# Last attention stage: the probability-share DMAs are split between two issuing queues, and the vector engine's per-batch step order is rearranged

A Trainium2 kernel in raw Bass, reviewed for correctness before it was run.

## The reference

~~~python
import numpy as np
import jax
import jax.numpy as jnp
def _softmax(x, axis=-1):
    return jax.nn.softmax(x, axis=axis)
def _gelu(x):
    return jax.nn.gelu(x, approximate=True)
def _silu(x):
    return jax.nn.silu(x)
def _sigmoid(x):
    return jax.nn.sigmoid(x)
def _layernorm(x, axis=-1, eps=1e-05):
    m = jnp.mean(x, axis=axis, keepdims=True)
    v = jnp.var(x, axis=axis, keepdims=True)
    return (x - m) / jnp.sqrt(v + eps)
def _scatter_add(tgt, idx, src, axis=0):
    return tgt.at[idx].add(src)
def _segment_sum(src, seg, n):
    return jax.ops.segment_sum(src, seg, n)
kernel_name = 'mk_conv_seq_d4_conv_nchw512_r2_53d69e'
def setup_inputs(seed: int=0):
    np.random.seed(seed)
    _w = jnp.asarray
    def _rec_inputs():
        import jax
        import jax.numpy as jnp
        _gk = jax.random.key(seed)
        x = -0.0003929 + 0.9999 * jax.random.normal(jax.random.fold_in(_gk, 1), (8, 256, 32, 32), jnp.float32)
        return x
    x = _rec_inputs()
    def _L0_conv_setup():
        import jax, jax.numpy as jnp
        import numpy as np
        LATENT_CH = 32
        def conv1x1(x, w):
            gain = 1.0 / np.sqrt(w.shape[1])
            return jnp.einsum('bchw,oc->bohw', x, w * gain)
        def casual_attention(q, k, v):
            score = jnp.einsum('bcn,bcm->bnm', q, k)
            score = jax.nn.softmax(score, axis=-1)
            return jnp.einsum('bnm,bcm->bnc', score, v)
        key = jax.random.key(seed)
        ks = jax.random.split(key, 8)
        B, C, H, W = (8, 256, 32, 32)
        L, P = (LATENT_CH, 128)
        return {'feature_map': jax.random.normal(ks[0], (B, C, H, W), jnp.float32), 'concepts': jax.random.normal(ks[1], (P, L), jnp.float32), 'w_theta': jax.random.normal(ks[2], (L, C), jnp.float32), 'w_phi': jax.random.normal(ks[3], (L, C), jnp.float32), 'w_g': jax.random.normal(ks[4], (L, C), jnp.float32), 'w_o': jax.random.normal(ks[5], (C, L), jnp.float32), 'gamma_sa': jnp.float32(0.1), 'gamma_moca': jnp.float32(0.1)}
    _L0_conv_all = _L0_conv_setup()
    _L0_conv_in = {k: v for k, v in _L0_conv_all.items() if k in ('concepts', 'w_theta', 'w_phi', 'w_g', 'w_o', 'gamma_sa', 'gamma_moca')}
    del _L0_conv_all
    def _L1_conv_setup():
        import jax, jax.numpy as jnp
        import numpy as np
        key = jax.random.key(seed)
        ks = jax.random.split(key, 5)
        B, C, H, W = (16, 256, 32, 32)
        K = 10
        return {'x': jax.random.normal(ks[0], (B, C, H, W), dtype=jnp.float32), 'conv_w': jax.random.normal(ks[1], (K, C), dtype=jnp.float32) * (1.0 / np.sqrt(C)), 'conv_b': jax.random.normal(ks[2], (K,), dtype=jnp.float32) * 0.01, 'lin1_w': jax.random.normal(ks[3], (4 * K, K), dtype=jnp.float32) * (1.0 / np.sqrt(K)), 'lin2_w': jax.random.normal(ks[4], (K, 4 * K), dtype=jnp.float32) * (1.0 / np.sqrt(4 * K)), 'gamma': jnp.ones((1,), dtype=jnp.float32)}
    _L1_conv_all = _L1_conv_setup()
    _L1_conv_in = {k: v for k, v in _L1_conv_all.items() if k in ('conv_w', 'conv_b', 'lin1_w', 'lin2_w', 'gamma')}
    del _L1_conv_all
    def _L2_conv_setup():
        import jax, jax.numpy as jnp
        import numpy as np
        N_GROUPS = 32
        N_HEADS = 8
        EPS = 1e-05
        def group_norm(x, scale, bias):
            B, C, T = x.shape
            xg = x.reshape(B, N_GROUPS, C // N_GROUPS, T).astype(jnp.float32)
            mean = xg.mean(axis=(2, 3), keepdims=True)
            var = xg.var(axis=(2, 3), keepdims=True)
            xn = ((xg - mean) * jax.lax.rsqrt(var + EPS)).reshape(B, C, T)
            return (xn * scale[None, :, None] + bias[None, :, None]).astype(x.dtype)
        key = jax.random.key(seed)
        ks = jax.random.split(key, 5)
        B, C, H, W = (8, 256, 32, 32)
        x = jax.random.normal(ks[0], (B, C, H, W), dtype=jnp.float32)
        gn_scale = jnp.ones((C,), dtype=jnp.float32)
        gn_bias = jnp.zeros((C,), dtype=jnp.float32)
        w_qkv = jax.random.normal(ks[1], (3 * C, C), dtype=jnp.float32) * C ** (-0.5)
        b_qkv = jax.random.normal(ks[2], (3 * C,), dtype=jnp.float32) * 0.02
        w_proj = jax.random.normal(ks[3], (C, C), dtype=jnp.float32) * C ** (-0.5)
        b_proj = jax.random.normal(ks[4], (C,), dtype=jnp.float32) * 0.02
        return {'x': x, 'gn_scale': gn_scale, 'gn_bias': gn_bias, 'w_qkv': w_qkv, 'b_qkv': b_qkv, 'w_proj': w_proj, 'b_proj': b_proj}
    _L2_conv_all = _L2_conv_setup()
    _L2_conv_in = {k: v for k, v in _L2_conv_all.items() if k in ('gn_scale', 'gn_bias', 'w_qkv', 'b_qkv', 'w_proj', 'b_proj')}
    del _L2_conv_all
    def _L3_conv_setup():
        import jax, jax.numpy as jnp
        import numpy as np
        NUM_HEADS = 8
        GROUPS = 32
        EPS = 1e-05
        key = jax.random.key(seed)
        k1, k2, k3 = jax.random.split(key, 3)
        B, C, H, W = (16, 256, 32, 32)
        x = jax.random.normal(k1, (B, C, H, W), dtype=jnp.float32)
        scale = C ** (-0.5)
        return {'x': x, 'norm_w': jnp.ones((C,), jnp.float32), 'norm_b': jnp.zeros((C,), jnp.float32), 'qkv_w': jax.random.normal(k2, (3 * C, C), dtype=jnp.float32) * scale, 'qkv_b': jnp.zeros((3 * C,), jnp.float32), 'proj_w': jax.random.normal(k3, (C, C), dtype=jnp.float32) * scale, 'proj_b': jnp.zeros((C,), jnp.float32)}
    _L3_conv_all = _L3_conv_setup()
    _L3_conv_in = {k: v for k, v in _L3_conv_all.items() if k in ('norm_w', 'norm_b', 'qkv_w', 'qkv_b', 'proj_w', 'proj_b')}
    del _L3_conv_all
    return {'x': x, 'L0_conv_concepts': _L0_conv_in['concepts'], 'L0_conv_w_theta': _L0_conv_in['w_theta'], 'L0_conv_w_phi': _L0_conv_in['w_phi'], 'L0_conv_w_g': _L0_conv_in['w_g'], 'L0_conv_w_o': _L0_conv_in['w_o'], 'L0_conv_gamma_sa': _L0_conv_in['gamma_sa'], 'L0_conv_gamma_moca': _L0_conv_in['gamma_moca'], 'L1_conv_conv_w': _L1_conv_in['conv_w'], 'L1_conv_conv_b': _L1_conv_in['conv_b'], 'L1_conv_lin1_w': _L1_conv_in['lin1_w'], 'L1_conv_lin2_w': _L1_conv_in['lin2_w'], 'L1_conv_gamma': _L1_conv_in['gamma'], 'L2_conv_gn_scale': _L2_conv_in['gn_scale'], 'L2_conv_gn_bias': _L2_conv_in['gn_bias'], 'L2_conv_w_qkv': _L2_conv_in['w_qkv'], 'L2_conv_b_qkv': _L2_conv_in['b_qkv'], 'L2_conv_w_proj': _L2_conv_in['w_proj'], 'L2_conv_b_proj': _L2_conv_in['b_proj'], 'L3_conv_norm_w': _L3_conv_in['norm_w'], 'L3_conv_norm_b': _L3_conv_in['norm_b'], 'L3_conv_qkv_w': _L3_conv_in['qkv_w'], 'L3_conv_qkv_b': _L3_conv_in['qkv_b'], 'L3_conv_proj_w': _L3_conv_in['proj_w'], 'L3_conv_proj_b': _L3_conv_in['proj_b']}
def reference(x, L0_conv_concepts, L0_conv_w_theta, L0_conv_w_phi, L0_conv_w_g, L0_conv_w_o, L0_conv_gamma_sa, L0_conv_gamma_moca, L1_conv_conv_w, L1_conv_conv_b, L1_conv_lin1_w, L1_conv_lin2_w, L1_conv_gamma, L2_conv_gn_scale, L2_conv_gn_bias, L2_conv_w_qkv, L2_conv_b_qkv, L2_conv_w_proj, L2_conv_b_proj, L3_conv_norm_w, L3_conv_norm_b, L3_conv_qkv_w, L3_conv_qkv_b, L3_conv_proj_w, L3_conv_proj_b):
    import jax
    import jax.numpy as jnp
    def _L0_conv_ref(feature_map, concepts, w_theta, w_phi, w_g, w_o, gamma_sa, gamma_moca):
        import jax, jax.numpy as jnp
        import numpy as np
        LATENT_CH = 32
        def conv1x1(x, w):
            gain = 1.0 / np.sqrt(w.shape[1])
            return jnp.einsum('bchw,oc->bohw', x, w * gain)
        def casual_attention(q, k, v):
            score = jnp.einsum('bcn,bcm->bnm', q, k)
            score = jax.nn.softmax(score, axis=-1)
            return jnp.einsum('bnm,bcm->bnc', score, v)
        B, C, H, W = feature_map.shape
        L = LATENT_CH
        HW = H * W
        th = conv1x1(feature_map, w_theta).reshape(B, L, HW)
        ph = conv1x1(feature_map, w_phi).reshape(B, L, HW)
        g = conv1x1(feature_map, w_g).reshape(B, L, HW)
        lat = casual_attention(th, ph, g).reshape(B, L, H, W)
        sa_out = gamma_sa * conv1x1(lat, w_o) + feature_map
        enc = conv1x1(sa_out, w_theta).reshape(B, L, HW)
        phi_c = concepts.T[None]
        phi_c = jnp.broadcast_to(phi_c, (B, L, concepts.shape[0]))
        lat2 = casual_attention(enc, phi_c, phi_c).reshape(B, L, H, W)
        out = gamma_moca * conv1x1(lat2, w_o) + sa_out
        return out
    def _L1_conv_ref(x, conv_w, conv_b, lin1_w, lin2_w, gamma):
        import jax, jax.numpy as jnp
        import numpy as np
        out_map = jnp.einsum('bchw,kc->bkhw', x, conv_w) + conv_b[None, :, None, None]
        prob = jax.lax.stop_gradient(out_map)
        wgt = jax.lax.stop_gradient(conv_w)
        norm_map = jnp.linalg.norm(prob, axis=1)
        norm_wgt = jnp.linalg.norm(wgt, axis=1)
        prob = prob / norm_wgt[None, :, None, None] / norm_map[:, None, :, :]
        pooled = prob.mean(axis=(2, 3))
        h = jax.nn.relu(pooled @ lin1_w.T)
        ratio = jax.nn.sigmoid(h @ lin2_w.T)
        out = jnp.einsum('bkhw,kc,bk->bchw', prob, wgt, ratio)
        return gamma[0] * out + x
    def _L2_conv_ref(x, gn_scale, gn_bias, w_qkv, b_qkv, w_proj, b_proj):
        import jax, jax.numpy as jnp
        import numpy as np
        N_GROUPS = 32
        N_HEADS = 8
        EPS = 1e-05
        def group_norm(x, scale, bias):
            B, C, T = x.shape
            xg = x.reshape(B, N_GROUPS, C // N_GROUPS, T).astype(jnp.float32)
            mean = xg.mean(axis=(2, 3), keepdims=True)
            var = xg.var(axis=(2, 3), keepdims=True)
            xn = ((xg - mean) * jax.lax.rsqrt(var + EPS)).reshape(B, C, T)
            return (xn * scale[None, :, None] + bias[None, :, None]).astype(x.dtype)
        B, C, H, W = x.shape
        T = H * W
        x2 = x.reshape(B, C, T)
        xn = group_norm(x2, gn_scale, gn_bias)
        qkv = jnp.einsum('oc,bct->bot', w_qkv, xn) + b_qkv[None, :, None]
        ch = C // N_HEADS
        qkv = qkv.reshape(B * N_HEADS, 3 * ch, T)
        q, k, v = (qkv[:, :ch], qkv[:, ch:2 * ch], qkv[:, 2 * ch:])
        scale = ch ** (-0.25)
        weight = jnp.einsum('bct,bcs->bts', q * scale, k * scale)
        weight = jax.nn.softmax(weight.astype(jnp.float32), axis=-1).astype(weight.dtype)
        a = jnp.einsum('bts,bcs->bct', weight, v)
        h = a.reshape(B, C, T)
        h = jnp.einsum('oc,bct->bot', w_proj, h) + b_proj[None, :, None]
        return (x2 + h).reshape(B, C, H, W)
    def _L3_conv_ref(x, norm_w, norm_b, qkv_w, qkv_b, proj_w, proj_b):
        import jax, jax.numpy as jnp
        import numpy as np
        NUM_HEADS = 8
        GROUPS = 32
        EPS = 1e-05
        B, C, H, W = x.shape
        N = H * W
        nh = NUM_HEADS
        hd = C // nh
        xg = x.reshape(B, GROUPS, C // GROUPS, N)
        mu = xg.mean(axis=(2, 3), keepdims=True)
        var = xg.var(axis=(2, 3), keepdims=True)
        h = ((xg - mu) * jax.lax.rsqrt(var + EPS)).reshape(B, C, N)
        h = h * norm_w[None, :, None] + norm_b[None, :, None]
        h = h.transpose(0, 2, 1)
        qkv = (h @ qkv_w.T + qkv_b).reshape(B, N, 3, nh, hd)
        q, k, v = (qkv[:, :, 0], qkv[:, :, 1], qkv[:, :, 2])
        attn = jnp.einsum('bnhd,bngd->bnhg', q, k) * hd ** (-0.5)
        attn = jax.nn.softmax(attn, axis=-1)
        o = jnp.einsum('bnhg,bngd->bnhd', attn, v).reshape(B, N, C)
        o = o @ proj_w.T + proj_b
        return x + o.transpose(0, 2, 1).reshape(B, C, H, W)
    def _gn(v, G=32, eps=1e-05):
        B_, C_, H_, W_ = v.shape
        g = v.reshape(B_, G, C_ // G, H_, W_)
        m = jnp.mean(g, axis=(2, 3, 4), keepdims=True)
        s = jnp.var(g, axis=(2, 3, 4), keepdims=True)
        return ((g - m) / jnp.sqrt(s + eps)).reshape(v.shape)
    def _ln_c(v, eps=1e-06):
        m = jnp.mean(v, axis=1, keepdims=True)
        s = jnp.var(v, axis=1, keepdims=True)
        return (v - m) / jnp.sqrt(s + eps)
    def _ln_t(v, eps=1e-05):
        m = jnp.mean(v, axis=-1, keepdims=True)
        s = jnp.var(v, axis=-1, keepdims=True)
        return (v - m) / jnp.sqrt(s + eps)
    def _to_tokens(v):
        B_, C_, H_, W_ = v.shape
        return v.reshape(B_, C_, H_ * W_).transpose(0, 2, 1)
    def _from_tokens(t, like):
        B_, C_, H_, W_ = like.shape
        return t.transpose(0, 2, 1).reshape(B_, C_, H_, W_)
    x = _L0_conv_ref(x, L0_conv_concepts, L0_conv_w_theta, L0_conv_w_phi, L0_conv_w_g, L0_conv_w_o, L0_conv_gamma_sa, L0_conv_gamma_moca)
    x = _L1_conv_ref(x, L1_conv_conv_w, L1_conv_conv_b, L1_conv_lin1_w, L1_conv_lin2_w, L1_conv_gamma)
    x = _L2_conv_ref(x, L2_conv_gn_scale, L2_conv_gn_bias, L2_conv_w_qkv, L2_conv_b_qkv, L2_conv_w_proj, L2_conv_b_proj)
    x = _L3_conv_ref(x, L3_conv_norm_w, L3_conv_norm_b, L3_conv_qkv_w, L3_conv_qkv_b, L3_conv_proj_w, L3_conv_proj_b)
    return x
_drawn_inputs = setup_inputs
def setup_inputs(seed=0):
    import zlib
    import numpy as np
    out = dict(_drawn_inputs(seed))
    spreads = {'L2_conv_gn_scale': (1.0, 0.2),
     'L2_conv_gn_bias': (0.0, 0.1),
     'L3_conv_norm_w': (1.0, 0.2),
     'L3_conv_norm_b': (0.0, 0.1),
     'L3_conv_qkv_b': (0.0, 0.1),
     'L3_conv_proj_b': (0.0, 0.1)}
    factors = {'L1_conv_conv_b': 37.052, 'L1_conv_lin1_w': 31.683, 'L1_conv_lin2_w': 31.539}
    for name, (base, spread) in spreads.items():
        noise = np.random.default_rng([zlib.crc32(name.encode()), seed]).standard_normal(out[name].shape)
        drawn = base * np.exp(spread * noise) if base else spread * noise
        out[name] = jnp.asarray(drawn.astype(out[name].dtype))
    for name, factor in factors.items():
        out[name] = (out[name] * factor).astype(out[name].dtype)
    return out
~~~

## The kernel before

This version passed the check below.

Parts that the change does not touch are left out, as marked.

~~~python
from contextlib import ExitStack
import concourse.bass as bass
from concourse import mybir
B, C, N, P = 8, 256, 1024, 128
CT = C // P
HALF = 512
MT = N // P
D = 32
H = P // D
K = 10
STEPS = 2 * MT
EXPS = H * STEPS
SLOTS = 7
TILES_HALF = MT // 2
POOL_TILES = (0, 1, 2, 3, 4, 5, 6)
POOL_SUMS = len(POOL_TILES) - 1
SUM_AT = 1
INVERT_AT = 3
RETURN_AT = 4
SPREAD_AT = 6
NHEAD = C // D
EPS = 1e-5
QK_COLS = CT * 2 * 2 * P
V_COLS = CT * C
P_COLS = CT * C
W3_COLS = CT * 3 * C
PAIRS = 8
TOK = 8
QUARTER = N // 4
UNITS = 8
POOL_HEADS = 7
FRONT_UNITS = ((0,), (1,), (2,), (3,), (4,), (5, 6), (7,), ())
class Tally:
    def __init__(self):
        self.k = 0
    def add(self, n=1):
        self.k += n
        return self.k
    def now(self):
        return self.k
class Ring:
    def __init__(self):
        self.free, self.step = list(range(SLOTS)), []
    def place(self):
        if self.step:
            return self.step.pop(0)
        self.free.append(self.free.pop(0))
        return self.free[-1]
    def skip(self, n):
        for _ in range(n):
# ... lines 51 to 55 left out
    def begin(self, jobs, single):
        held = []
        def take():
            if not self.free:
                self.free.append(held.pop(0))
            self.step.append(self.free.pop(0))
            return self.step[-1]
        for _ in range(H):
            held.append(take())
# ... lines 65 to 69 left out
def places(job, single):
    if job[0] == "v":
        return 2 if single else 1
    return {"max": 2, "late": 2, "stats": 0, "negate": 0, "apply": 0, "reread": 0, "concepts": 4, "softmax": 0, "turn": 4,
            "classes": 2, "norms": 2, "pool": 0, "regate": 0, "write": 4}.get(job[0], 1)
def wait(eng, sem, value):
    if value > 0:
        eng.wait_ge(sem, value)
QK_ORDER = ((1, 0), (0, 0), (1, 1), (0, 1))
def maxima(half):
    return [("max", half, n) for n in range(4 * TILES_HALF)]
def window_jobs(post=False, nxt=True, gn=False, ahead=0, trail=True, single=False, side=()):
    jobs = [[] for _ in range(STEPS)]
# ... lines 83 to 110 left out
    for step, stage in side:
        jobs[step].append(stage)
    return [job + waves for job, waves in zip(jobs, late)]
AFTER = [("reread", 0), ("encode", 0), ("concepts", 0), ("softmax", 0), ("encode", 1), ("turn", 0), ("mix", 0),
         ("concepts", 1), ("softmax", 1), ("turn", 1), ("mix", 1), ("reread", 1), ("classes",), ("norms",),
         ("pool",), ("hidden",), ("gates",), ("regate",)]
WRITES = [("write", _n) for _n in range(2 * CT)]
AFTER_AT = (3, 3, 4, 5, 5, 6, 7, 7, 8, 9, 10, 10, 11, 12, 13, 13, 14, 15)
START = [("v", 0)] + maxima(0)[:8] + [("v", 1)] + maxima(0)[8:] + [("negate", 0), ("flip", 0), ("weights",)]
ENTRY = ([(1, ("apply",))] + list(zip((2, 3, 5, 7, 8, 10, 11, 12), (("front", _n) for _n in range(UNITS))))
         + [(MT + 1, ("stats", 0, 2)), (MT + 3, ("stats", 1, 2)), (MT + 5, ("gn", 0, 2)), (MT + 7, ("gn", 1, 2))])
def after_jobs():
    jobs = window_jobs(nxt=False, side=[(3, ("spread", -1))] + list(zip(AFTER_AT, AFTER)))
    jobs[SPREAD_AT].remove(("spread", -1))
    return jobs
def first_jobs():
    tiles = maxima(0)
# ... lines 128 to 135 left out
    jobs[("write", 1)] = [("flip", 0)]
    return jobs
def program(nc, x, w_l0, w_o, w_o_t, concepts, concepts_t, gammas, conv_w, conv_wt, conv_b, lin1_t, lin2_t,
            qk_pack, v_pack, p_pack, w3_pack, b3_row, p3_pack, masks, consts, out):
    f32, f32r, bf16 = mybir.dt.float32, mybir.dt.float32r, mybir.dt.bfloat16
    ALU, ACT, AX = mybir.AluOpType, mybir.ActivationFunctionType, mybir.AxisListType
# ... lines 142 to 144 left out
    with ctx:
        def sb(name, shape, dt=f32):
            return ctx.enter_context(nc.sbuf_tensor(name, shape, dt))
        def sem(name):
            return ctx.enter_context(nc.semaphore(name))
        X = sb("X", [P, B, CT, N])
        HI = [sb(f"HI{i}", [P, 2, N], f32r) for i in range(2)]
        LO = [sb(f"LO{i}", [P, 2, N], f32r) for i in range(2)]
        NMR = sb("NMR", [P, 2, HALF], f32r)
        ONER = sb("ONER", [P, P], f32r)
        WRK = sb("WRK", [P, 2, 2 * N])
        LB = sb("LB", [P, P + C], f32r)
        VT = [sb(f"VT{i}", [P, MT, P]) for i in range(2)]
        PR = sb("PR", [P, 8, 2 * HALF])
        ACC = sb("ACC", [P, 2, 2 * HALF])
        OHU = [sb(f"OHU{i}", [P, 2, HALF]) for i in range(2)]
        OH = [[OHU[i][:, h, :] for h in range(2)] for i in range(2)]
        RC = sb("RC", [P, HALF])
        R16 = sb("R16", [P, HALF // D])
        MX = sb("MX", [P, H, TILES_HALF, 2])
        NMX = sb("NMX", [P, H, D], f32r)
        ONES = sb("ONES", [P, P])
        XIN, XRES, XN = X[:, 0], X[:, 1], X[:, 2]
        WREG = X[:, 3].rearrange("p t n -> p (t n)")
        WREG2 = X[:, 4].rearrange("p t n -> p (t n)")
        WREG3 = X[:, 6].rearrange("p t n -> p (t n)")
        WQK_ALL = WREG[:, 0:QK_COLS + 8]
        WQK = WQK_ALL[:, 0:QK_COLS].rearrange("p (t u w c) -> p t u w c", t=CT, u=2, w=2)
        BQK = WQK_ALL[:, QK_COLS:QK_COLS + 4].rearrange("p (u w) -> p u w", u=2)
        GNS = WQK_ALL[:, QK_COLS + 4:QK_COLS + 6]
        GNB = WQK_ALL[:, QK_COLS + 6:QK_COLS + 8]
        V_AT = QK_COLS + P
        WV_ALL = WREG[:, V_AT:V_AT + V_COLS + C]
        WV = WV_ALL[:, 0:V_COLS].rearrange("p (t c) -> p t c", t=CT)
        BV = WV_ALL[:, V_COLS:V_COLS + C]
        WP_ALL = WREG2[:, 0:P_COLS + CT]
        WP = WP_ALL[:, 0:P_COLS].rearrange("p (t c) -> p t c", t=CT)
        BP = WP_ALL[:, P_COLS:P_COLS + CT]
# ... lines 183 to 190 left out
        TWO = slice(3 * D, 3 * D + 2)
        B3 = WREG2[TWO, P_COLS + 8:P_COLS + 8 + C]
        MASKS = WREG2[0:TOK, P_COLS + 8 + C:P_COLS + 8 + C + P + 64]
        def exps(s, pair):
            return PR[:, (2 * s + pair) % 8, :]
        QD = [X[:, 3].rearrange("p t n -> p (t n)").rearrange("p (n h) -> p n h", h=NHEAD),
              X[:, 5].rearrange("p t n -> p (t n)").rearrange("p (n h) -> p n h", h=NHEAD)]
        KD = [WRK[:, 0].rearrange("p (g n) -> p g n", g=NHEAD),
              X[:, 7].rearrange("p t n -> p (t n)").rearrange("p (g n) -> p g n", g=NHEAD)]
        LOV = WRK[:, 1].rearrange("p (i c) -> p i c", c=C)
        VTV = [VT[n].rearrange("p m c -> p (m c)").rearrange("p (i c) -> p i c", c=C) for n in range(2)]
        VC = [[LOV[:, i, :] for i in range(MT)], [VTV[i // 4][:, i % 4, :] for i in range(MT)]]
        PV = [PR[:, 2 * n:2 * n + 2, :].rearrange("p a q -> p (a q)") for n in range(2)]
        M3 = sb("M3", [P, PAIRS * 4])
        R3 = sb("R3", [P, 2, PAIRS * 4])
        OT = ACC[:, :, :]
        MA = sb("MA", [TOK, P], bf16)
        MB = sb("MB", [TOK, HALF], bf16)
        ONE2 = LB[:, 0:P]
        BZ = LB[:, P:P + C]
        BN6 = sb("BN6", [P, CT, 2, 6])
        MV = sb("MV", [P, CT, 2])
        MG = sb("MG", [P, CT])
        DEV = sb("DEV", [P, CT])
        S2 = sb("S2", [P, CT])
        VE = sb("VE", [P, CT])
        RSTD = sb("RSTD", [P, CT])
        GA = sb("GA", [P, CT])
        GT = sb("GT", [P, CT])
        GB = sb("GB", [P, CT])
        MHALF = sb("MHALF", [P, CT])
        CST = sb("CST", [P, 4 * P + H + TILES_HALF])
        IDENT, GROUP, BLOCK, BMASK = (CST[:, 0:P], CST[:, P:2 * P], CST[:, 2 * P:3 * P], CST[:, 3 * P:3 * P + H])
        SPREAD = CST[:, 3 * P + H:4 * P + H]
        PICK = CST[:, 4 * P + H:4 * P + H + TILES_HALF]
        WL0 = sb("WL0", [P, CT, 3 * D])
        WO = sb("WO", [P, H, C])
        WOT = WO[:, 0, :]
        WON = sb("WON", [P, CT, D])
        GG = sb("GG", [P, 2, D])
        CON = sb("CON", [P, D])
        CONT = sb("CONT", [P, H, P])
        GAM = sb("GAM", [P, 3])
        CW = sb("CW", [P, C])
        CW3 = sb("CW3", [P, C])
        CWT = sb("CWT", [P, CT, D])
        CB = sb("CB", [P, 1])
        L1T = sb("L1T", [P, 4 * K])
        L2T = sb("L2T", [4 * K, D])
        ZB = sb("ZB", [P, P])
        RW = sb("RW", [P, 1])
        RWS = sb("RWS", [P, 1])
        WORK = [(WRK[:, 0], WRK[:, 1]),
                (PR[:, 0:2, :].rearrange("p a n -> p (a n)"), PR[:, 2:4, :].rearrange("p a n -> p (a n)"))]
        LATC = [OHU[g].rearrange("p h q -> p (h q)") for g in range(2)]
        LAT = [VT[g].rearrange("p t c -> p (t c)") for g in range(2)]
        ENC = sb("ENC", [P, HALF])
        E = [WORK[g][0].rearrange("p (j q) -> p j q", q=P) for g in range(2)]
        PT = [WORK[g][1].rearrange("p (j q) -> p j q", q=HALF) for g in range(2)]
        OM = [WORK[g][0][:, 0:N] for g in range(2)]
        SQ = [WORK[g][0][:, N:2 * N] for g in range(2)]
        NRM = [WORK[g][1][:, 0:N] for g in range(2)]
        NRI = [WORK[g][1][:, N:2 * N] for g in range(2)]
        LAT2 = NRM
        PRB = SQ
        CWR = [LATC[g][:, 0:C] for g in range(2)]
        CM4 = sb("CM4", [P, 4, H])
        CS = sb("CS", [P, 4 * H])
        CR = sb("CR", [P, 4 * H])
        POOLED = sb("POOLED", [P, 1])
        PM = sb("PM", [P, H])
        HID = sb("HID", [4 * K, H])
        ZE = sb("ZE", [P, 1])
        RG = sb("RG", [P, 1])
        S4 = ctx.enter_context(nc.psum_tensor("S4", [P, 4, HALF], f32))
        RB = ctx.enter_context(nc.psum_tensor("RB", [P, 2, HALF], f32))
        AV = ctx.enter_context(nc.psum_tensor("AV", [P, HALF], f32))
        SUM = ctx.enter_context(nc.psum_tensor("SUM", [P, HALF], f32))
        RING = [S4[:, n, :] for n in range(4)] + [RB[:, 0, :], RB[:, 1, :], SUM[:, :]]
        RING_SUM, RING_LAST = 6, 5
        FRONT = RB[:, 0, :]
        CP = [SUM[:, C * n:C * n + C].rearrange("p (r j g) -> p r j g", r=PAIRS, j=4) for n in range(2)]
        CPV = [SUM[:, C * n:C * n + (NHEAD - POOL_HEADS) * 4 * NHEAD].rearrange("p (h j g) -> p h j g", j=4, g=NHEAD)
# ... lines 274 to 277 left out
        SC = [WO[:, n, :].rearrange("p (r j g) -> p r j g", r=PAIRS, j=4) for n in range(2)]
        PTK = WO[:, 2:4, :].rearrange("p s (h j g) -> p s h j g", h=NHEAD, j=4)
# ... lines 280 to 328 left out
        e_done3 = sem("e_done3")
        p_ready3 = sem("p_ready3")
        p_in3 = [sem(f"p_in3{n}") for n in range(2)]
        pv_pool3 = sem("pv_pool3")
        pv_dve3 = sem("pv_dve3")
        p_kept3 = sem("p_kept3")
        o_ready3 = sem("o_ready3")
        tr_done3 = sem("tr_done3")
        ot_done3 = sem("ot_done3")
        block = ctx.enter_context(nc.Block())
        def iteration(i, window):
            u = 2 * i + 2
            last = isinstance(i, int) and i == B - 1
            first = isinstance(i, int) and i == 0
            window(u, 0, window_jobs(post=not first, gn=True, ahead=int(first), trail=not first), i)
            window(u + 1, 1, window_jobs(nxt=not last, ahead=0 if last else 2, side=ENTRY if last else ()), i)
        TILES = MT * B
        P_DMAS = PAIRS
        def tokens(n):
            i = n % MT
            first = QUARTER * (i % 4) + P * (i // 4)
            return slice(first, first + P)
        def super_tile(ap, st):
            return ap.rearrange("p (j u) -> p j u", u=QUARTER)[:, :, P * st:P * st + P]
        def xn3(b):
            return X[:, 0] if b % 2 else XN
        def quarters(ap):
            return ap.rearrange("p (j u) -> p j u", u=P)
        @block.sync
        def _(sp):
            def load(dst, src, s):
                sp.dma_start(dst, src).then_inc(s, 16)
            load(WL0[:, :, :], w_l0.rearrange("(t p) o -> p t o", p=P), w_first)
            for b in range(H):
                load(X[:, b], x_d[b], x_in[0])
            load(CST[:, :], consts, cst_in)
            load(GAM[:, :], gammas.broadcast_to([P, 3]), w_in)
            load(CON[:, :], concepts, w_in)
            sp.wait_ge(zeroed, 1)
            load(CWT[:, :, 0:K], conv_wt.rearrange("(t p) o -> p t o", p=P), w_in)
            load(L2T[:, 0:K], lin2_t, w_in)
            load(WON[:, :, :], w_o.rearrange("(t p) l -> p t l", p=P), w_in)
            for j in range(H):
                load(WOT[D * j:D * j + D, :], w_o_t, w_in)
                load(CONT[D * j:D * j + D, j, :], concepts_t, w_in)
                load(CW[D * j:D * j + K, :], conv_w, w_in)
                load(CB[D * j:D * j + K, :], conv_b, w_in)
                load(L1T[D * j:D * j + K, :], lin1_t, w_in)
            for b in range(H, B):
                load(X[:, b], x_d[b], x_in[1])
            for g in range(2):
                sp.wait_ge(x_final, g + 1)
                for b in range(H * g, H * g + H):
# ... lines 382 to 394 left out
                    load(P3_ALL, p3_pack, w3_in)
                    load(W3_ALL, w3_pack, w3_in)
                    load(B3, b3_row.broadcast_to([2, C]), masks_in)
                    load(MASKS, masks, masks_in)
                else:
                    wait(sp, y_ready, i)
                    load(out_d[i - 1], XRES, y_out)
                wait(sp, y_out, 16 * i)
                load(XRES, out_d[i], xres_in)
            for i in range(B):
                sp_iteration(i)
            def load_xres(b):
                for t in range(CT):
                    load(XRES3[b % 2][t], out_d[b, :, t], xres_in)
            def next_xin(b):
                if b == 1:
                    sp.wait_ge(xn_ready, CT * (B + 1))
                else:
                    sp.wait_ge(v_full3, MT * (b - 1))
                load(xn3(b), out_d[b], xin_in)
            def share(b, st):
                S = 2 * b + st
                sp.wait_ge(p_ready3, S + 1)
                if b > 0:
                    sp.wait_ge(pv_pool3, MT * (b - 1) + 4 * st + 4)
                    sp.wait_ge(p_kept3, 2 * (b - 1) + st + 1)
                for pair in range(PAIRS):
                    load(PTK[2 * TOK * pair:2 * TOK * pair + 2 * TOK, st].rearrange("t h j g -> t (h j g)"),
                         SC[st][:, pair].rearrange("p j g -> p (j g)"), p_in3[st])
            def store(b):
                sp.wait_ge(y_ready, B + b + 1)
                for t in range(CT):
                    load(out_d[b, :, t], XRES3[b % 2][t], y_out)
            next_xin(1)
            for b in range(B):
                if b == 0:
                    share(0, 0)
                    next_xin(2)
                    share(0, 1)
                    sp.wait_ge(y_ready, B)
                    load_xres(1)
                    load(out_d[B - 1], XRES, y_out)
                    sp.wait_ge(y_out, 16 * B)
                    load_xres(0)
                    continue
                if b < B - 2:
                    next_xin(b + 2)
                share(b, 0)
                if b > 1:
                    sp.wait_ge(y_out, 16 * (B + CT * (b - 1)))
                    load_xres(b)
                share(b, 1)
                if b > 0:
                    store(b - 1)
            store(B - 1)
            sp.wait_ge(y_out, 16 * (B + CT * B))
        @block.tensor
        def _(pe):
# ... lines 453 to 457 left out
            def fill(reader, tally, back):
# ... lines 459 to 461 left out
                held[slot] = (reader, tally.now() - back)
                return RING[slot]
            def fill_until(reader, value):
                slot = ring.place()
                if slot in held:
                    wait(pe, *held[slot])
                held[slot] = (reader, value)
                return RING[slot]
            def bank():
                drained.add()
                return fill(ring_free, drained, 0)
            def all_read():
                wait(pe, ring_free, drained.now())
# ... lines 475 to 492 left out
            def max_scores(u, par, half, n):
                keys, t, pair = n // (2 * TILES_HALF), n // 2 % TILES_HALF, n % 2
                if n % (2 * TILES_HALF) == 0:
                    wait(pe, ring_free, max(kept_qk[u, 0, half], kept_qk[u, 1, keys]))
                first = HALF * half + P * t
                for h in (2 * pair, 2 * pair + 1):
                    mm(bank(), HI[par][D * h:D * h + D, 0, first:first + P],
                       HI[par][D * h:D * h + D, 1, HALF * keys:HALF * keys + HALF],
# ... lines 501 to 594 left out
            def front_qk(b, unit):
                which, pair = unit // 4, unit % 4
                if unit == 0:
                    pe.wait_ge(xn_ready, CT * (B + b + 1))
# ... lines 599 to 602 left out
                else:
                    wait(pe, v_kept3, MT)
                    wait(pe, qk_kept3, 2 * (UNITS * b + unit))
                    dst = FRONT
                for h in (2 * pair, 2 * pair + 1):
                    for t in range(CT):
                        for j in range(4):
# ... lines 610 to 798 left out
            def scores3(b, st):
                pe.wait_ge(qk_kept3, 2 * UNITS * (b + 1))
                wait(pe, s_used3, 2 * b + st)
                for j in range(4):
                    mm(S4[:, j, :], MA[:, :], MB[:, :], start=True, stop=False, skip_group_check=True)
                for g in range(2 * PAIRS):
                    cg, pair = g % 2, g // 2
                    for j in range(4):
                        first = P * st + 2 * TOK * pair + TOK * cg
                        row = slice(D * j, D * j + D)
                        last = mm(S4[64 * cg:64 * cg + 64, j, 64 * pair:64 * pair + 64],
                                  QD[b % 2][row, first:first + TOK, :].rearrange("p t h -> p (t h)"),
                                  KD[b % 2][row, :, first:first + TOK],
                                  start=False, stop=True, skip_group_check=True)
                last.then_inc(s_full3, 1)
# ... lines 814 to 869 left out
        def _(act):
            cs = Tally()
            ring = Ring()
            def keep_values(u, par, half):
                wait(act, av_done, STEPS * u + MT * (half + 1))
                wait(act, norm_done, 2 * u + half)
                nc.scalar.activation(OH[par][half], AV[:, :], ACT.Copy).then_inc(half_kept, 1)
            def keep_sums(n):
                wait(act, half_done, n + 1)
                wait(act, norm_done, n)
                nc.scalar.activation(RC[:, :], RING[ring.place()], ACT.Copy).then_inc(half_kept, 1)
                wait(act, half_kept, 2 * n + 2)
                act.dma_start(R16[:, :],
                              RC[0:P:D, :].rearrange("h (p c) -> h p c", p=D)).then_inc(sums_in, 16)
            def return_inverse(n):
                wait(act, inverted, n + 1)
                act.dma_start(RC[0:P:D, :].rearrange("h (p c) -> h p c", p=D),
                              R16[:, :]).then_inc(inverse_in, 16)
            def apply3(batch):
                wait(act, pool_gn, 4 * (batch + 1))
                src = XIN if batch == B else xn3(batch - B)
                for t in range(CT):
                    nc.scalar.activation(xn3(batch - B)[:, t], src[:, t], ACT.Identity, bias=GB[:, t:t + 1],
                                         scale=GA[:, t:t + 1]).then_inc(xn_ready, 1)
            def keep_qk(b, unit, bank):
                which, pair = unit // 4, unit % 4
                act.wait_ge(qk_full3, UNITS * b + unit + 1)
                for h in (2 * pair, 2 * pair + 1):
                    dst = QD[b % 2][:, :, h] if which == 0 else KD[b % 2][:, h, :]
                    nc.scalar.activation(dst, bank[:, QUARTER * (h % 2):QUARTER * (h % 2) + QUARTER], ACT.Identity,
                                         bias=BQK3[:, NHEAD * which + h:NHEAD * which + h + 1]
                                         ).then_inc(qk_kept3, 1)
            def keep_first(n, bank):
                act.wait_ge(v_full3, 2 * n + 2)
                nc.scalar.activation(LOV[:, 2 * n:2 * n + 2, :].rearrange("p i c -> p (i c)"), bank,
                                     ACT.Copy).then_inc(v_kept3, 2)
            def keep_v(b, i):
                n = MT * b + i
                act.wait_ge(v_full3, n + 1)
                wait(act, pv_pool3, n - 2 * MT + 1)
                wait(act, pv_dve3, n - 2 * MT + 1)
                nc.scalar.activation(VC[b % 2][i], AV[:, C * (n % 2):C * (n % 2) + C],
                                     ACT.Copy).then_inc(v_kept3, 1)
            def window(u, par, jobs, i):
                early = par == 1 and i is None
                for s in range(STEPS):
# ... lines 916 to 920 left out
                    for h in range(H):
                        pair, one = h // 2, h % 2
                        wait(act, st_full, EXPS * u + H * s + h + 1)
                        if one == 0:
                            prior = s - 4
                            wait(act, av_done, STEPS * u + prior + 1)
                            if prior % MT in POOL_TILES:
                                wait(act, pool_used, 2 * POOL_SUMS * (2 * u + prior // MT)
                                     + 2 * max(POOL_TILES.index(prior % MT) - 1, 0) + pair + 1)
                            else:
                                wait(act, half_done, 2 * u + prior // MT + 1)
                        nc.scalar.activation(exps(s, pair)[:, HALF * one:HALF * one + HALF],
                                             RING[ring.place()], ACT.Exp,
                                             scale=1.0 if i is None else float(D) ** -0.5
# ... lines 935 to 951 left out
            def after(g, stage):
                if stage[0] == "concepts":
                    act.wait_ge(cs_ready, cs.add())
                    nc.scalar.activation(E[g], E[g], ACT.Exp).then_inc(act_done, 1)
                elif stage[0] == "norms":
                    act.wait_ge(cs_ready, cs.add())
                    nc.scalar.activation(NRM[g], NRM[g], ACT.Sqrt).then_inc(act_done, 1)
                elif stage[0] == "gates":
                    act.wait_ge(cs_ready, cs.add())
                    nc.scalar.activation(ZE[:, :], ZE[:, :], ACT.Sigmoid).then_inc(act_done, 1)
            act.wait_ge(cs_ready, cs.add())
            nc.scalar.activation(RWS[:, :], RW[:, :], ACT.Sqrt).then_inc(act_done, 1)
            window(0, 0, window_jobs(trail=False, single=True), None)
            window(1, 1, after_jobs(), None)
            keep_values(1, 1, 1)
            keep_sums(3)
            return_inverse(3)
            for stage in AFTER:
                after(1, stage)
            ring.reset()
            for i in range(B):
                iteration(i, window)
            def exp3(b, st):
                act.wait_ge(s_ready3, 2 * b + st + 1)
                nc.scalar.activation(CP[st], CP[st], ACT.Exp,
                                     scale=float(D) ** -0.5).then_inc(e_done3, 1)
            def keep_p(b, st):
                act.wait_ge(p_in3[st], 16 * P_DMAS * (b + 1))
                wait(act, pv_dve3, MT * b + 4 * st)
                nc.scalar.activation(CPV[st], PTK[:, st, POOL_HEADS:NHEAD], ACT.Copy).then_inc(p_kept3, 1)
            def keep_o(n):
                act.wait_ge(tr_done3, n + 1)
                nc.scalar.activation(OT[:, :, tokens(n)],
                                     AV[:, 0:C].rearrange("p (t q) -> p t q", t=CT),
                                     ACT.Copy).then_inc(ot_done3, 1)
            ring.only(RING_LAST)
            keep_values(2 * B + 1, 1, 1)
            keep_first(0, AV[:, :])
            exp3(0, 0)
            keep_first(1, FRONT)
            keep_first(2, AV[:, :])
            apply3(B + 1)
            keep_first(3, FRONT)
            exp3(0, 1)
            keep_sums(2 * (2 * B + 1) + 1)
            act.wait_ge(p_ready3, 2)
            keep_p(0, 0)
            return_inverse(2 * (2 * B + 1) + 1)
            for b in range(B + 1):
                for k in range(MT):
                    n = MT * b + k - 5
                    if 0 < b < B and k in (1, 5):
                        exp3(b, k // 4)
                    if b < B and k in (3, 7) and (b, k) != (0, 3):
                        keep_p(b, k // 4)
                    if b < B - 1:
                        for unit in FRONT_UNITS[k]:
                            keep_qk(b + 1, unit, FRONT)
                    if 0 <= n < TILES:
                        keep_o(n)
                    if b < B - 1:
                        keep_v(b + 1, k)
                    if b < B - 2 and k == (6 if b else 7):
                        apply3(B + b + 2)
        @block.gpsimd
        def _(pool):
            gn = Tally()
            def norm_factors(batch, scale, bias):
                wait(pool, var_ready, batch + 1)
                def link(ins):
                    ins.then_inc(pool_gn, 1)
                    wait(pool, pool_gn, gn.add())
                link(nc.gpsimd.tensor_tensor(RSTD[:, :], VE[:, :], MHALF[:, :], ALU.pow))
                link(nc.gpsimd.tensor_tensor(GA[:, :], RSTD[:, :], scale, ALU.mult))
                link(nc.gpsimd.tensor_tensor(GT[:, :], MG[:, :], GA[:, :], ALU.mult))
                link(nc.gpsimd.tensor_tensor(GB[:, :], bias, GT[:, :], ALU.subtract))
            def norm_apply(batch):
                pool.wait_ge(wqk_in, 16)
                norm_factors(batch, GNS, GNB)
                for t in range(CT):
                    nc.gpsimd.tensor_scalar(XN[:, t], XIN[:, t], GA[:, t:t + 1], GB[:, t:t + 1],
                                            ALU.mult, ALU.add).then_inc(xn_ready, 1)
            def window(u, par, jobs, i):
                for s in range(STEPS):
                    half, mt = s // MT, s % MT
                    if mt in POOL_TILES[1:]:
                        rank = POOL_TILES.index(mt)
                        for pair in range(2):
                            wait(pool, exp_done, EXPS * u + H * s + 2 * pair + 2)
                            if rank == 1:
                                wait(pool, half_done, 2 * u + half)
                                so_far = exps(s - 1, pair)
                            else:
                                wait(pool, pool_used, 2 * POOL_SUMS * (2 * u + half) + 2 * (rank - 2)
                                           + pair + 1)
                                so_far = ACC[:, pair, :]
                            nc.gpsimd.tensor_tensor(ACC[:, pair, :], so_far, exps(s, pair),
                                                    ALU.add).then_inc(pool_used, 1)
                    if jobs and ("gn", 1, 1) in jobs[s]:
# ... lines 1051 to 1061 left out
            def products(n):
                b, i = n // MT, n % MT
                st, j = i // 4, i % 4
                pool.wait_ge(p_in3[st], 16 * P_DMAS * (b + 1))
                pool.wait_ge(v_kept3, n + 1)
                wait(pool, o_ready3, n - 1)
                heads = slice(0, POOL_HEADS)
                grid = [P, POOL_HEADS, D, NHEAD]
                nc.gpsimd.tensor_tensor(
                    PV[n % 2].rearrange("p (h d g) -> p h d g", h=NHEAD, d=D)[:, heads],
                    PTK[:, st, heads, j, :].unsqueeze(2).broadcast_to(grid),
                    VC[b % 2][i].rearrange("p (g d) -> p d g", d=D).unsqueeze(1).broadcast_to(grid),
                    ALU.mult).then_inc(pv_pool3, 1)
            norm_factors(B + 1, GNS3, GNB3)
            pool.wait_ge(av_done, STEPS * (2 * B + 2))
# ... lines 1077 to 1084 left out
        def _(dve):
# ... lines 1086 to 1092 left out
            def bank():
                wait(dve, ring_full, drained.add())
                return RING[ring.place()]
            def own():
                dve.wait_ge(ring_free, drained.now())
# ... lines 1098 to 1116 left out
            def row_max(half, n):
                keys, t, pair = n // (2 * TILES_HALF), n // 2 % TILES_HALF, n % 2
                for h in (2 * pair, 2 * pair + 1):
                    nc.vector.tensor_reduce(out=MX[:, h, t, keys:keys + 1], in_=bank(), op=ALU.max,
                                            axis=AX.X).then_inc(ring_free, 1)
# ... lines 1122 to 1370 left out
            for i in range(B):
                iteration(i, window)
                if i == 0:
# ... lines 1374 to 1376 left out
                    nc.vector.tensor_copy(MB[:, :].rearrange("p (r q) -> p r q", q=64),
                                          MASKS[:, P:P + 64].unsqueeze(1).broadcast_to([TOK, PAIRS, 64]))
                    own()
                    dve.sem_inc(masked, 1)
# ... lines 1381 to 1390 left out
            def step(ins):
                ins.then_inc(dve_step, 1)
                return steps.add()
            def centre(b, st):
                S, rows = 2 * b + st, CP[st].rearrange("p r j g -> p (r j) g")
                dve.wait_ge(s_full3, S + 1)
                scored = nc.vector.tensor_reduce(
                    out=CP[st].rearrange("p r j g -> p j r g"),
                    in_=S4[:, :, :].rearrange("p j (r g t) -> p j r g t", r=PAIRS, g=NHEAD),
                    op=ALU.max, axis=AX.X)
                scored.then_inc(s_used3, 1)
                dve.wait_ge(s_used3, S + 1)
                link(nc.vector.tensor_reduce(out=M3[:, :], in_=rows, op=ALU.max, axis=AX.X))
                nc.vector.tensor_tensor(rows, rows, M3[:, :].unsqueeze(2).broadcast_to([P, 4 * PAIRS, NHEAD]),
                                        ALU.subtract).then_inc(s_ready3, 1)
            def weigh(b, st):
                S, rows = 2 * b + st, CP[st].rearrange("p r j g -> p (r j) g")
                dve.wait_ge(e_done3, S + 1)
                wait(dve, p_in3[st], 16 * P_DMAS * b)
                link(nc.vector.tensor_reduce(out=R3[:, 0, :], in_=rows, op=ALU.add, axis=AX.X))
                link(nc.vector.reciprocal(R3[:, 1, :], R3[:, 0, :]))
                nc.vector.tensor_tensor(SC[st].rearrange("p r j g -> p (r j) g"), rows,
                                        R3[:, 1, :].unsqueeze(2).broadcast_to([P, 4 * PAIRS, NHEAD]),
                                        ALU.mult).then_inc(p_ready3, 1)
            def products(n):
                b, i = n // MT, n % MT
# ... lines 1417 to 1427 left out
            def outputs(n):
                dve.wait_ge(pv_dve3, n + 1)
                dve.wait_ge(pv_pool3, n + 1)
                wait(dve, tr_done3, n - 1)
                nc.vector.tensor_reduce(out=O3[n % 2], in_=PV[n % 2].rearrange("p (c g) -> p c g", g=NHEAD),
                                        op=ALU.add, axis=AX.X).then_inc(o_ready3, 1)
            def residual3(b, st, o):
                src = bank()
                if st == 0 and o == 0:
                    dve.wait_ge(xres_in, 16 * (B + CT * max(b + 1, 2)))
                cols = super_tile(XRES3[b % 2][o], st)
                nc.vector.scalar_tensor_tensor(out=cols, in0=quarters(src), scalar=BP3[:, o:o + 1], in1=cols,
                                               op0=ALU.add, op1=ALU.add).then_inc(ring_free, 1)
                if st == 1 and o == CT - 1:
                    own()
                    dve.sem_inc(y_ready, 1)
            ring.only(RING_LAST)
            centre(0, 0)
            weigh(0, 0)
            centre(0, 1)
            weigh(0, 1)
            dve.wait_ge(av_done, STEPS * (2 * B + 2))
            dve.wait_ge(pool_used, 2 * POOL_SUMS * 2 * (2 * B + 2))
            for b in range(B + 1):
                for k in range(MT):
                    n = MT * b + k - 4
                    if b > 0 and k in (2, 3, 6, 7):
                        residual3(b - 1, k // 4, 0 if k in (2, 6) else 1)
                    if 0 < b < B - 2 and k in (4, 5):
                        group_stats(k - 4, B + b + 2)
                    if 0 < b < B and k in (1, 5):
                        weigh(b, k // 4)
                    if 0 <= n < TILES:
                        outputs(n)
                    if 0 <= n + 1 < TILES:
                        products(n + 1)
                    if 0 < b < B and k in (0, 4):
                        centre(b, k // 4)
                    if b < B - 2 and k == (2 if b else 4):
                        statistics(B + b + 2)
                    if b == 0 and k == 3:
                        invert(2 * (2 * B + 1) + 1)
                    if b == 0 and k == 4:
                        normalise(1, 1)
                    if b == 0 and k == 5:
                        group_stats(0, B + 2)
                        ring.only(0, 1, 2, 3)
                    if b == 0 and k in (5, 6):
                        for o in range(CT):
                            residual(o, k - 5, B - 1, BP)
                    if b == 0 and k == 6:
                        ring.only(RING_LAST)
                        group_stats(1, B + 2)
def kernel(**inputs):
    import numpy as np
    import concourse.bacc as bacc
    from concourse.bass_utils import run_bass_kernel_spmd
    a = {k: np.asarray(v) for k, v in inputs.items()}
    def column(v):
        return v.reshape(CT, P).T
    def rows(w):
        return w.T.reshape(CT, P, C).transpose(1, 0, 2)
    def heads(v):
        return np.tile(v.reshape(NHEAD, D).T, (4, 1))
    def packs(wq, wk, wv, wp, bq, bk, bv, bp, scale, bias):
        qk = np.stack([rows(wq).reshape(P, CT, 2, P), rows(wk).reshape(P, CT, 2, P)], axis=3)
        bqk = np.stack([column(bq), column(bk)], axis=2)
        return (np.concatenate([qk.reshape(P, -1), bqk.reshape(P, -1), column(scale), column(bias)], axis=1),
                np.concatenate([rows(wv).reshape(P, -1), np.broadcast_to(bv[None], (P, C))], axis=1),
                np.concatenate([rows(wp).reshape(P, -1), column(bp)], axis=1))
# ... lines 1498 to 1505 left out
    pick = np.tile(np.eye(D)[:, :TILES_HALF], (H, 1))
    consts = np.concatenate([eye, np.kron(np.eye(P // 8), np.full((8, 8), 0.125)), block, block[:, ::D], spread, pick],
                            axis=1).astype(np.float32)
    arrays = {
# ... lines 1510 to 1530 left out
        "masks": np.concatenate([np.tile(np.repeat(np.eye(TOK), NHEAD, axis=1), (1, 2)),
                                 np.tile(-2.0 ** 100 * (1 - np.eye(TOK)), (1, NHEAD))],
# ... lines 1533 to 1537 left out
    for name, v in arrays.items():
        v = np.ascontiguousarray(v)
        fed[f"in_{name}"] = v
        args.append(nc.dram_tensor(f"in_{name}", v.shape, mybir.dt.from_np(v.dtype), kind="ExternalInput").ap())
    args.append(nc.dram_tensor("out_y", (B, C, N), mybir.dt.float32, kind="ExternalOutput").ap())
    program(nc, *args)
    r = run_bass_kernel_spmd(nc, [fed], core_ids=[0])
    return r.results[0]["out_y"].reshape(B, C, 32, 32)
~~~

## The change

The eight small SBUF-to-SBUF DMAs that move each super-tile's softmax weights from `SC` to `PTK` were all issued from the sync queue. For every batch after the first, the odd pairs now go out from the ACT queue, which halves the serial issue time before `keep_p` and the products can start. On the vector engine `weigh` moves behind `outputs` and `products` of the same step, so the engine does useful work while the exponentials are computed instead of waiting on `e_done3`.

~~~diff
--- before.py
+++ after.py
@@ -351,8 +351,11 @@
         def super_tile(ap, st):
             return ap.rearrange("p (j u) -> p j u", u=QUARTER)[:, :, P * st:P * st + P]
         def xn3(b):
             return X[:, 0] if b % 2 else XN
+        def share_pair(st, pair):
+            return (PTK[2 * TOK * pair:2 * TOK * pair + 2 * TOK, st].rearrange("t h j g -> t (h j g)"),
+                    SC[st][:, pair].rearrange("p j g -> p (j g)"))
         def quarters(ap):
             return ap.rearrange("p (j u) -> p j u", u=P)
         @block.sync
         def _(sp):
@@ -417,11 +420,10 @@
                 sp.wait_ge(p_ready3, S + 1)
                 if b > 0:
                     sp.wait_ge(pv_pool3, MT * (b - 1) + 4 * st + 4)
                     sp.wait_ge(p_kept3, 2 * (b - 1) + st + 1)
-                for pair in range(PAIRS):
-                    load(PTK[2 * TOK * pair:2 * TOK * pair + 2 * TOK, st].rearrange("t h j g -> t (h j g)"),
-                         SC[st][:, pair].rearrange("p j g -> p (j g)"), p_in3[st])
+                for pair in range(0, PAIRS, 1 if b == 0 else 2):
+                    load(*share_pair(st, pair), p_in3[st])
             def store(b):
                 sp.wait_ge(y_ready, B + b + 1)
                 for t in range(CT):
                     load(out_d[b, :, t], XRES3[b % 2][t], y_out)
@@ -974,8 +976,13 @@
             def exp3(b, st):
                 act.wait_ge(s_ready3, 2 * b + st + 1)
                 nc.scalar.activation(CP[st], CP[st], ACT.Exp,
                                      scale=float(D) ** -0.5).then_inc(e_done3, 1)
+            def share(b, st):
+                act.wait_ge(p_ready3, 2 * b + st + 1)
+                wait(act, pv_pool3, MT * (b - 1) + 4 * st + 4)
+                for pair in range(1, PAIRS, 2):
+                    act.dma_start(*share_pair(st, pair)).then_inc(p_in3[st], 16)
             def keep_p(b, st):
                 act.wait_ge(p_in3[st], 16 * P_DMAS * (b + 1))
                 wait(act, pv_dve3, MT * b + 4 * st)
                 nc.scalar.activation(CPV[st], PTK[:, st, POOL_HEADS:NHEAD], ACT.Copy).then_inc(p_kept3, 1)
@@ -1001,8 +1008,10 @@
                 for k in range(MT):
                     n = MT * b + k - 5
                     if 0 < b < B and k in (1, 5):
                         exp3(b, k // 4)
+                    if 0 < b < B and k in (2, 6):
+                        share(b, k // 4)
                     if b < B and k in (3, 7) and (b, k) != (0, 3):
                         keep_p(b, k // 4)
                     if b < B - 1:
                         for unit in FRONT_UNITS[k]:
@@ -1454,14 +1463,14 @@
                     if b > 0 and k in (2, 3, 6, 7):
                         residual3(b - 1, k // 4, 0 if k in (2, 6) else 1)
                     if 0 < b < B - 2 and k in (4, 5):
                         group_stats(k - 4, B + b + 2)
-                    if 0 < b < B and k in (1, 5):
-                        weigh(b, k // 4)
                     if 0 <= n < TILES:
                         outputs(n)
                     if 0 <= n + 1 < TILES:
                         products(n + 1)
+                    if 0 < b < B and k in (1, 5):
+                        weigh(b, k // 4)
                     if 0 < b < B and k in (0, 4):
                         centre(b, k // 4)
                     if b < B - 2 and k == (2 if b else 4):
                         statistics(B + b + 2)
~~~

## The check

The check is the build for the chip, then a run in the instruction-level simulator with its race detector on. The run must end, and the outputs must be finite and agree with the reference within bounds. The ways it can end:

A. it passes
B. a data race: two accesses to the same memory (SBUF, PSUM or DRAM) that nothing orders, a PSUM bank conflict among them
C. a semaphore race: a wait that different increments can meet, or an increment or clear that is not ordered with a wait and can change what the wait sees
D. deadlock or hang: instructions wait on each other for ever, whether the build finds the cycle, the simulator stops, or the run times out
E. NaN or inf turns up in an output or on the way
F. wrong values: finite, but they differ from the reference by more than the check allows
G. a read of memory that was never written or still holds another tile's data, or an access out of bounds
H. the build refuses the kernel: no space, an operand or instruction that the hardware rules do not allow, or a check of the builder such as low-precision accumulation
I. the chip stops the program with an error

## The review, before the run

**Share counts.** For b = 0, SP issues all 8 pairs. For b > 0, SP issues pairs 0, 2, 4, 6 and ACT issues 1, 3, 5, 7, so `p_in3[st]` still gains 8·16 = 128 per batch. `keep_p` and the Pool `products` wait for 128(b+1). `weigh(b+1, st)` waits for 128(b+1) before it releases the next share through `p_ready3`. No increment of a later batch can therefore fill an earlier wait, even with two queues. Safe.

**SC and PTK reuse.**
- `SC[st]` is written by `weigh`, and both queues wait on `p_ready3` at 2b+st+1 before reading it.
- `PTK[:, st]` is read by Pool, and the ACT `share` waits `pv_pool3` at 8(b-1)+4st+4, the same value SP uses.
- `PTK[:, st]` is also read by ACT's own `keep_p(b-1, st)`, and the new `share` has no `p_kept3` wait. Program order alone would not cover a DMA. The DVE has already consumed `CPV` of batch b-1 for both super-tiles when it reaches `weigh(b, 0)`, since products(8b-4) comes first. So `p_ready3` carries that order, assuming the elided DVE `products` waits on `p_kept3`, as its reading of `CPV` requires.

**Deadlock.**
- ACT's `share(b, 0)` at k = 2 needs `weigh(b, 0)`, which now follows outputs(8b-3) and products(8b-2).
- outputs(8b-3) needs `tr_done3` ≥ 8b-4, already met by ACT's keep_o(8b-4) at k = 1. It also needs Pool product 8b-3, which depends on nothing later in ACT.
- `exp3(b, 0)` is at ACT k = 1, ahead of `share`.
- For st = 1, `keep_p(b, 0)` at k = 3 and keep_o(8b) at k = 5 precede the `share` at k = 6.

No cycle found.

**Values and layouts.** `share_pair` returns the same slices as before. `weigh(b, 0)` at k = 1 still precedes products(8b) at k = 3, and `weigh(b, 1)` at k = 5 precedes products(8b+4) at k = 7. No arithmetic changes.

**The SUM bank, the least trusted place.** `CP[0]`, `CP[1]`, `CPV[0]` and `CPV[1]` all lie in one PSUM bank: `CP = [SUM[:, C * n:C * n + C]...]`, with `CPV` over the first 32 columns of each half. ACT touches this bank in `exp3` (read and write `CP[st]`) and in `keep_p` (write `CPV[st]`). DVE touches it in `centre`, in `weigh`, and in `products` through `CPV`. Under the Trainium skill's "PSUM — Partial Sum Buffer" page, ScalarE and VectorE must not access the same bank and quadrant together, even at disjoint columns.

The old code keeps the two engines apart. `keep_p` waits `pv_dve3` at 8b+4st, four more than reuse of the bytes needs. `act.wait_ge(p_ready3, 2)` before `keep_p(0, 0)` has no byte-level reason either. For `exp3`, the protection was that the DVE's next `SUM` access after `centre` was `weigh`, which begins with `dve.wait_ge(e_done3, S + 1)`.

The reorder removes that protection:
- b = 1, st = 0: `centre(1, 0)` ends k = 0 and raises `s_ready3` to 3, which releases `exp3(1, 0)` on `CP[0]`, columns 0–255. At k = 1 the DVE runs outputs(5) and then products(6), which reads `CPV[1]`, columns 256–287. Only afterwards does it reach `weigh(1, 0)` and wait on `e_done3`.
- b = 1, st = 1: `centre(1, 1)` at k = 4 releases `exp3(1, 1)` on `CP[1]`. At k = 5 products(10) reads `CPV[0]` before `weigh(1, 1)`.

Nothing visible orders either pair. `exp3` waits only on `s_ready3`, raised before that product. The waits the product plausibly has (`p_kept3`, `v_kept3`) were met by earlier ACT work. outputs(5) waits on `pv_pool3`, `pv_dve3` and `tr_done3`, none of which implies `e_done3` ≥ 3.

The bytes are disjoint, so values would probably survive a simulation. outputs(5) is also a long reduction, so the two accesses may not overlap in time. A detector that works from ordering would still report a bank conflict between ACT's Exp on `CP` and DVE's multiply from `CPV`. The elided body of the DVE `products` is the one remaining uncertainty.

Chances: A 0.15, B 0.77, C 0.02, D 0.03, E 0.005, F 0.01, G 0.005, H 0.005, I 0.005.

Forecast: B.

## The result

The version failed with a data race.

~~~text
PsumBankConflict: PSUM bank conflict (core 0): Activation READ(SUM) and the earlier DVE READ(SUM) both use PSUM bank 7, partitions 0-31, and nothing orders them: the earlier instruction is DVE instruction #1833 and engine Activation is only synchronized with DVE instructions through #1831. Two engines may not access one 2048-byte PSUM bank within the same 32-partition quadrant at the same time, reads included and whether or not their bytes overlap (here partitions 0-127 on DVE and 0-127 on Activation): the bank is one single-ported RAM per partition and the hardware does not arbitrate. On trn2 the NEFF runs to completion and NRT reports TRAINIUM_NC_ERROR_TYPE_PSUM_COLLISION (NRT_EXEC_COMPLETED_WITH_ERR, code 1004), a colliding read can return corrupted data and a colliding Activation or DVE write is mostly dropped; measured for every pairing of a PE write, an Activation read or write and a DVE read or write in one block, clean across quadrants and across banks. Order the two with a semaphore wait, or put them on different banks. (neuron-cc's scheduler fences such pairs, in a pass concourse does not run; Tile serializes the accesses to each PSUM bank.)
Prior Instruction I-25216 : DVE TensorTensor wait:S[o_ready3]>=5 out=[dt.float32@PR_set+1792:[[8192, 128], [1, 256]]] in=[dt.float32@SUM_set+272:[[512, 128], [32, 1], [0, 32], [1, 8]], dt.float32@WRK_set+3584:[[4096, 128], [1, 32], [32, 8]]] op=AluOpType.mult  update:S[pv_dve3]++1
Current Instruction I-18874 : ACT Activation wait:S[s_ready3]>=3 out=[dt.float32@SUM_set:[[512, 128], [1, 256]]] in=[dt.float32@SUM_set:[[512, 128], [1, 256]], 0, 0.1767766952966369, 0] func=ActivationFunctionType.Exp  update:S[e_done3]++1
~~~

## The repair

A later version passed the same check. Against the failing version:

~~~diff
--- before.py
+++ after.py
@@ -1460,22 +1460,22 @@
             for b in range(B + 1):
                 for k in range(MT):
                     n = MT * b + k - 4
                     if b > 0 and k in (2, 3, 6, 7):
                         residual3(b - 1, k // 4, 0 if k in (2, 6) else 1)
                     if 0 < b < B - 2 and k in (4, 5):
                         group_stats(k - 4, B + b + 2)
                     if 0 <= n < TILES:
                         outputs(n)
+                    if 0 < b < B and k in (1, 5):
+                        weigh(b, k // 4)
                     if 0 <= n + 1 < TILES:
                         products(n + 1)
-                    if 0 < b < B and k in (1, 5):
-                        weigh(b, k // 4)
                     if 0 < b < B and k in (0, 4):
                         centre(b, k // 4)
                     if b < B - 2 and k == (2 if b else 4):
                         statistics(B + b + 2)
                     if b == 0 and k == 3:
                         invert(2 * (2 * B + 1) + 1)
                     if b == 0 and k == 4:
                         normalise(1, 1)
                     if b == 0 and k == 5:
~~~

## Why

**The two accesses.** The tool names a DVE TensorTensor and an ACT Exp, and both can be identified from its text.

- The DVE instruction writes `PR_set+1792`. `PV[0]` starts at 0 and head 7 starts at 7·256 = 1792, so n is even.
- It reads `WRK_set+3584`. `LOV` starts at 2048, and 2048 + 6·256 = 3584, so i = 6.
- It reads `SUM_set+272`. `CPV[1]` starts at column 256, and j = 2 adds 16.
- It waits `o_ready3` ≥ 5, which is n − 1, so this is `products(6)`. It is issued at b = 1, k = 1, where n = 8 + 1 − 4 = 5 and the call is `products(n + 1)`.
- The ACT instruction waits `s_ready3` ≥ 3. That is 2b + st + 1 with b = 1 and st = 0, so it is `exp3(1, 0)` on `CP[0]`, columns 0 to 255 of `SUM`.

The columns are disjoint. `SUM` is [P, 512] fp32, 2048 bytes per partition, so it is one bank, and both instructions touch all 128 partitions.

**The order that was lost.** `centre(1, 0)` is the last DVE step of k = 0. Its final subtract raises `s_ready3` to 3, which is all that `exp3(1, 0)` waits for.

Before the change, the next DVE call was `weigh(1, 0)`, which starts with `dve.wait_ge(e_done3, S + 1)`. Every later DVE access to the bank therefore came after the Exp.

The change puts `weigh` after `outputs(n)` and `products(n + 1)`. The DVE now runs outputs(5) and products(6) between the subtract and the wait on `e_done3`. The Exp is ordered after the subtract only, and nothing orders products(6) against it.

The tool's numbers fit: ACT is synchronized through DVE #1831, and the conflicting instruction is #1833. That matches subtract, reduction, product if each counts once, though the numbering itself is not shown.

By the same reading, `centre(1, 1)` at k = 4 releases `exp3(1, 1)` while products(10) at k = 5 reads `CPV[0]`. Later batches repeat both cases. The tool's report names only the first pair, so these others are read from the code and not seen in a run.

**The repair.** It moves the two `weigh` lines up, between `outputs` and `products`. At b = 1, k = 1 the DVE now runs outputs(5), then `weigh(1, 0)` with its wait on `e_done3` ≥ 3, then products(6). The Exp's completion now precedes the product through that semaphore and the DVE's own program order. At k = 5 the same holds for exp3(1, 1) and products(10).

This is a cure. It restores a real wait between the two engines and does not merely hide the pair from the checker. The repaired version passed with only this move.

`outputs` may stay ahead of the wait. Its input is `PV`, in SBUF, and the passing run shows that its output `O3`, declared in lines left out, makes no conflict. Part of the intended overlap therefore survives.

**What is unrelated.** `share_pair`, the halved SP loop, the ACT `share` and its calls at k = 2 and 6 are all kept in the version that passed.

**Not settled.** The trace does not show whether the two instructions would overlap in time. The checker reports missing order and not a measured collision.

## On a chip

It could do harm. The Trainium skill's page "PSUM — Partial Sum Buffer" reports that a ScalarE and a VectorE access to one bank and quadrant at the same time, reads included and at disjoint columns, raise `PSUM_COLLISION` (status 1004) and mostly return wrong data to colliding readers. Whether they meet depends on when ACT runs `exp3(1, 0)` compared with when the DVE, after outputs(5) and its waits, reaches products(6), which nothing shown settles.

## The review in hindsight

The review was right, and named the very pair the tool reports: `exp3(1, 0)` on `CP[0]` against products(6) on `CPV[1]`. The deciding step was asking what had kept the two engines apart in the passing version. It found the answer in `weigh`'s opening `dve.wait_ge(e_done3, S + 1)`, and then checked what the reorder placed in front of that wait. Treating `SUM` as one bank, not as separate column ranges, made the disjoint bytes irrelevant.

There is one small flaw. The review says "The DVE has already consumed `CPV` of batch b-1 for both super-tiles when it reaches `weigh(b, 0)`". At that point products(8b-1), issued at k = 2, has still to read `CPV[1]`. The conclusion needs only that `keep_p` has read `PTK`, which products(8b-4) already implies if it waits on `p_kept3`, so the result stands.

## What to carry to other kernels

When a step that begins with a cross-engine wait is moved later, list every instruction that now runs before the wait and check each against what the other engine may be doing. In PSUM make that check by 2 KiB bank and 32-partition quadrant, since disjoint columns and read-read pairs still conflict between two engines. A wait that looks needed only for its own step's data may also be the only thing keeping a shared bank exclusive.
